# A change to a kernel

A Trainium2 kernel in raw Bass. Each change is traced through the code before it is run; then its result is given, and at the end why.

## The inputs

From the reference program:

~~~python
kernel_name = 'mk_prb_d1_jaxref_r2_11a9bf'
_drawn_inputs = setup_inputs
def setup_inputs(seed: int=0):
    np.random.seed(seed)
    _w = jnp.asarray
    def _L0_attn_setup():
        import jax, jax.numpy as jnp
        import numpy as np
        B, S, E = (2, 1024, 512)
        H, W_SIZE = (16, 128)
        D = E // H
        key = jax.random.key(seed)
        ks = jax.random.split(key, 7)
        std = 1.0 / np.sqrt(E)
        return {'x': jax.random.normal(ks[0], (B, S, E), dtype=jnp.float32), 'Wq': jax.random.normal(ks[1], (E, E), dtype=jnp.float32) * std, 'bq': jax.random.normal(ks[2], (E,), dtype=jnp.float32) * std, 'Wk': jax.random.normal(ks[3], (E, E), dtype=jnp.float32) * std, 'bk': jax.random.normal(ks[4], (E,), dtype=jnp.float32) * std, 'Wv': jax.random.normal(ks[5], (E, E), dtype=jnp.float32) * std, 'bv': jax.random.normal(ks[6], (E,), dtype=jnp.float32) * std}
    _L0_attn_in = _L0_attn_setup()
    def _L0_ffn_setup():
        import math
        import jax, jax.numpy as jnp
        import numpy as np
        CAPACITY_FACTOR = 1.25
        key = jax.random.key(seed)
        ks = jax.random.split(key, 5)
        B, S, H, F, E = (4, 2048, 512, 512, 32)
        scale_in = 1.0 / math.sqrt(H)
        scale_mid = 1.0 / math.sqrt(F)
        return {'x': jax.random.normal(ks[0], (B, S, H), dtype=jnp.float32), 'w_router': jax.random.normal(ks[1], (H, E), dtype=jnp.float32) * scale_in, 'w_gate': jax.random.normal(ks[2], (E, H, F), dtype=jnp.float32) * scale_in, 'w_up': jax.random.normal(ks[3], (E, H, F), dtype=jnp.float32) * scale_in, 'w_down': jax.random.normal(ks[4], (E, F, H), dtype=jnp.float32) * scale_mid}
    _L0_ffn_in = _L0_ffn_setup()
    _d = {'L0_attn_x': _L0_attn_in['x'], 'L0_attn_Wq': _L0_attn_in['Wq'], 'L0_attn_bq': _L0_attn_in['bq'], 'L0_attn_Wk': _L0_attn_in['Wk'], 'L0_attn_bk': _L0_attn_in['bk'], 'L0_attn_Wv': _L0_attn_in['Wv'], 'L0_attn_bv': _L0_attn_in['bv'], 'L0_ffn_w_router': _L0_ffn_in['w_router'], 'L0_ffn_w_gate': _L0_ffn_in['w_gate'], 'L0_ffn_w_up': _L0_ffn_in['w_up'], 'L0_ffn_w_down': _L0_ffn_in['w_down']}
    _x0 = _d['L0_attn_x']
    _d['L0_attn_x'] = jax.random.normal(jax.random.fold_in(jax.random.key(seed), 1), (8, 1024, 512), dtype=_x0.dtype)
    del _x0
    return _d
def setup_inputs(seed=0):
    import zlib
    import numpy as np
    out = dict(_drawn_inputs(seed))
    spreads = {}
    factors = {'L0_attn_Wq': 2.833, 'L0_attn_bq': 8.0, 'L0_attn_bk': 8.0, 'L0_attn_bv': 8.0}
    for name, (base, spread) in spreads.items():
        noise = np.random.default_rng([zlib.crc32(name.encode()), seed]).standard_normal(out[name].shape)
        drawn = base * np.exp(spread * noise) if base else spread * noise
        out[name] = jnp.asarray(drawn.astype(out[name].dtype))
    for name, factor in factors.items():
        out[name] = (out[name] * factor).astype(out[name].dtype)
    return out
~~~

## The kernel

This version passes the check below. Parts that the changes do not touch are left out, as marked.

~~~python
from contextlib import ExitStack
import numpy as np
import concourse.bass as bass
from concourse import mybir
ALU = mybir.AluOpType
ACT = mybir.ActivationFunctionType
F32 = mybir.dt.float32
F32R = mybir.dt.float32r
BF16 = mybir.dt.bfloat16
U32 = mybir.dt.uint32
I32 = mybir.dt.int32
P = 128
class Once:
    def __init__(self, engine):
        self.engine = engine
        self.passed = {}
    def wait_ge(self, sem, value):
        if value > self.passed.get(id(sem), 0):
            self.passed[id(sem)] = value
            self.engine.wait_ge(sem, value)
def build(nc, x, Wq, bq, Wk, bk, Wv, bv, w_router, w_gate, w_up, w_down, out):
    B, S, E = x.shape
    H = 16
    D = E // H
    CH = E // D
    HT = S // CH
    BAND = 128
    TOK = B * S
    NX, _, FF = w_gate.shape
    CAP = -(-5 * TOK // (4 * NX))
    SLOTS = NX * CAP
    KT = E // P
    QH = 4
    QT = QH * HT
    NQ = TOK // QT
    QB = H // QH
    NT = S // P
    NS = NQ * NT
    TT = P // CH
    TPQ = QT // P
    NTOK = TOK // P
# ... lines 42 to 48 stand in the diff
    RS = 4
    wide_of = [min(P, CAP - r * P) for r in range(NR)]
    HALF, LAST = E // 2, NR - 1
    assert wide_of[LAST] == P // 2
    SCALE = float(D) ** -0.5
    FAR = float(1 << 20)
    TERMS = ((0, 0), (0, 1), (1, 0))
    assert BAND == P and QT == 256 and TT == 8 and FF == E and E == 512
    x_rows = x.rearrange("b s e -> (b s) e")
# ... lines 58 to 64 stand in the diff
        first = max(T - 1, 0)
        return first, min(T + 2, NT) - first
    turn_list = [(s, jj) for s in range(NS) for jj in range(window(s % NT)[1])]
    turn_no = {key: n for n, key in enumerate(turn_list)}
    turned_count = {}
    moved = [0, 0]
# ... lines 71 to 84 stand in the diff
        def sb(name, shape, dt=F32, c=None):
            return (c or ctx).enter_context(nc.sbuf_tensor(name, shape, dt))
        def ps(name, shape):
            return ctx.enter_context(nc.psum_tensor(name, shape, F32))
        p_score = ps("p_score", [P, 2, 512])
        p_turn = ps("p_turn", [P, 2, 512])
        p_att = ps("p_att", [P, 512])
        p_proj = ps("p_proj", [P, 2, 512])
        p_misc = ps("p_misc", [P, 512])
        token_of = sb("token_of", [P, NR, NX], U32)
        gate_of = sb("gate_of", [P, NR, NX])
        half_row_of = sb("half_row_of", [P, NX], U32)
        which_half = sb("which_half", [P, 1])
        ident = sb("ident", [P, P])
        slot_of = sb("slot_of", [P, NTOK], U32)
        id_gate = sb("id_gate", [P, NTOK, 2])
        c1 = ctx.enter_context(ExitStack())
        def sb1(name, shape, dt=F32):
            return sb(name, shape, dt, c1)
        wt = sb1("wt", [P, 3, 2, KT, E], F32R)
        q_land = sb1("q_land", [96, CH, QT], F32R)
        ks = [sb1("ks0", [96, CH, QT], F32R)]
        stage = sb1("stage", [P, 2, KT, QT])
        bias_v = sb1("bias_v", [P, E])
        xt = sb1("xt", [P, 2, KT, QT], F32R)
        xn = sb1("xn", [P, TPQ, E])
        res = sb1("res", [P, XR, E])
        prob = sb1("prob", [P, SR, 3 * P])
        ks.append(sb1("ks1", [96, CH, QT], F32R))
        bias = sb1("bias", [P, 3, KT])
        wr = sb1("wr", [P, KT, NX])
        wr_parts = sb1("wr_parts", [P, KT, 2, NX], F32R)
        mask = sb1("mask", [P, CH, 3 * TT])
        qn = sb1("qn", [96, QT, CH], F32R)
        row_max = sb1("row_max", [P, 2, NT, QH])
        vsum = sb1("vsum", [P, 2, NT], F32R)
        far_pick = sb1("far_pick", [2 * NT, NT])
        ones2 = sb1("ones2", [P, 2])
        stats = sb1("stats", [P, TPQ, 6])
        moments = sb1("moments", [P, TPQ, 2])
        rstd = sb1("rstd", [P, TPQ])
        veps = sb1("veps", [P, TPQ])
        newton = sb1("newton", [P, TPQ])
        tri = sb1("tri", [P, P], BF16)
        ones_bf = sb1("ones_bf", [P, P], BF16)
        ex_iota = sb1("ex_iota", [P, NX])
        logitT = sb1("logitT", [2 * NX, QT])
        logit = sb1("logit", [P, TPQ, NX])
        logit_lo = sb1("logit_lo", [P, TPQ, NX])
        top = sb1("top", [P, TPQ, 8])
        top_i = sb1("top_i", [P, TPQ, 8], U32)
        top_f = sb1("top_f", [P, TPQ])
        ntop = sb1("ntop", [P, TPQ])
        expl = sb1("expl", [P, TPQ, NX])
        expsum = sb1("expsum", [P, TPQ])
        onehot = sb1("onehot", [P, 2, NX], BF16)
        seen = sb1("seen", [P, 2, NX], BF16)
        pos_junk = sb1("pos_junk", [P, TPQ, NX])
        pos = sb1("pos", [P, TPQ])
        rej = sb1("rej", [P, TPQ])
        slot_f = sb1("slot_f", [P, TPQ])
        probT = sb1("probT", [P, PR, QH * P])
        vn = sb1("vn", [P, 2, NT, P])
        attT = sb1("attT", [P, 4 * P])
        far_e = sb1("far_e", [P, 4 * P])
        neg_max = sb1("neg_max", [P, 2, NT, QH])
        e_out = sb1("e_out", [P, 2, NT, QH])
        row_sum = sb1("row_sum", [P, 2, NT, QH])
        den = sb1("den", [P, 2, NT, QH])
        rden = sb1("rden", [P, 2, NT, QH])
        n_out = sb1("n_out", [P, NT, QH])
# ... lines 156 to 162 stand in the diff
        tab_rows = q_land[0:NX, :, :].bitcast(F32).rearrange("n c t -> n (c t)")[:, 0:2 * NR * P]
        c1.close()
        xg = sb("xg", [P, 2, NR, E])
        wraw_first = sb("wraw_first", [P, RE, KT, FF])
        xe = [sb("xe0", [P, 2, KT, CAP], F32R)]
        wsplit_first = sb("wsplit_first", [P, RS - 1, 2, KT, FF], F32R)
        yb = sb("yb", [P, 2, NR, E])
        xe.append(sb("xe1", [P, 2, KT, CAP], F32R))
        wraw_rest = sb("wraw_rest", [P, RW - RE, KT, FF])
        wsplit_rest = sb("wsplit_rest", [P, 1, 2, KT, FF], F32R)
        sg = sb("sg", [P, 2, CAP])
        hid = sb("hid", [P, 2, KT, CAP])
        hparts = sb("hparts", [P, 2, KT, LAST * P], F32R)
        wraw = [wraw_first[:, i] for i in range(RE)] + [wraw_rest[:, i] for i in range(RW - RE)]
        wsplit = [wsplit_first[:, i] for i in range(RS - 1)] + [wsplit_rest[:, 0]]
        s_const, s_tab, s_bv, s_wr = sem("s_const"), sem("s_tab"), sem("s_bv"), sem("s_wr")
        s_wraw = [sem(f"s_wraw{i}") for i in range(3)]
        s_wturn, s_whi, s_wlo = sem("s_wturn"), sem("s_whi"), sem("s_wlo")
        s_pick, s_rsplit = sem("s_pick"), sem("s_rsplit")
        s_x = [sem(f"s_x{i}") for i in range(XR)]
        s_stats, s_mom, s_veps, s_seed = sem("s_stats"), sem("s_mom"), sem("s_veps"), sem("s_seed")
        s_newton, s_xn, s_resadd = sem("s_newton"), sem("s_xn"), sem("s_resadd")
        s_sum = [sem(f"s_sum{i}") for i in range(XR)]
        s_xnst = [sem(f"s_xnst{i}") for i in range(TPQ)]
        s_xturn, s_xhi, s_xlo = sem("s_xturn"), sem("s_xhi"), sem("s_xlo")
        s_proj, s_pout, s_phi, s_plo = sem("s_proj"), sem("s_pout"), sem("s_phi"), sem("s_plo")
        s_projv, s_vadd, s_vst = sem("s_projv"), sem("s_vadd"), sem("s_vst")
        s_q = [sem(f"s_q{i}") for i in range(3)]
        s_k = [[sem(f"s_k{i}{j}") for j in range(3)] for i in range(2)]
        s_v = [sem(f"s_v{i}") for i in range(2)]
        s_copy = sem("s_copy")
        s_logit, s_logT, s_logturn, s_route = sem("s_logit"), sem("s_logT"), sem("s_logturn"), sem("s_route")
        s_expl, s_place, s_scatter = sem("s_expl"), sem("s_place"), sem("s_scatter")
        s_score, s_masked, s_negm = sem("s_score"), sem("s_masked"), sem("s_negm")
        s_exp, s_eout, s_turn = sem("s_exp"), sem("s_eout"), sem("s_turn")
        s_turned = [sem("s_turned_act"), sem("s_turned_dve")]
        s_pv, s_att = sem("s_pv"), sem("s_att")
# ... lines 200 to 213 stand in the diff
        s_hhi, s_hlo, s_down, s_y = sem("s_hhi"), sem("s_hlo"), sem("s_down"), sem("s_y")
        ROUTE = 18
        R_LO, R_LOGIT, R_MAX, R_NTOP, R_IDX, R_TOPF, R_HOT, R_SEEN, R_POS, R_REJ, R_SLOTF, R_SLOT, R_GATE = (
            1, 2, 3, 5, 6, 8, 9, 11, 13, 15, 16, 17, 18)
        N_CONST = 27
        LAST_Q = NS - NT
        def xe_bank(n):
            return p_proj[:, (n + 1) % 2, :] if n < NR else p_misc[:]
        turn_banks = [p_turn[:, 0, :], p_turn[:, 1, :], p_score[:, 0, :], p_score[:, 1, :]]
        def wait_hi(w, i):
            if i < 2:
                w.wait_ge(s_first, 2 * i + 1)
            else:
                w.wait_ge(s_ehi, i - 1)
        def wait_lo(w, i):
            x_, which = divmod(i, 3)
            if i < 2:
                w.wait_ge(s_first, 2 * i + 2)
            elif which == 2:
                w.wait_ge(s_eloP, x_ + 1)
            else:
                w.wait_ge(s_eloD, 2 * (x_ - 1) + which + 1)
        def landing(q, which):
            return (q_land, s_q, 0, 1, 2) if which == 0 else (ks[q % 2], s_k[q % 2], 0, 2, 1)
        def wide(v):
            return v.unsqueeze(2).broadcast_to([P, 4 * QH, D])
        def cols(v):
            return v.rearrange("p (n d) -> p n d", d=D)
        def tg(v):
            return v.rearrange("p t g -> p (t g)")
        def pe_program(engine):
            w = Once(engine)
            e = engine
            def turn_weights(i):
                w.wait_ge(s_const, N_CONST)
                w.wait_ge(s_wraw[i], 32)
                src = raw_qkv[i].rearrange("p (t e) -> p t e", t=KT)
                for k in range(KT):
                    if i:
                        w.wait_ge(s_whi, KT * (i - 1) + k + 1)
                        w.wait_ge(s_wlo, KT * (i - 1) + k + 1)
# ... lines 255 to 447 left out
            def turn_table():
# ... lines 449 to 451 left out
                for r in range(NR):
# ... lines 453 to 456 left out
            def turn_xe(x_, r):
                wd = wide_of[r]
                n = NR * x_ + r
                w.wait_ge(s_xg[x_ % 2], 16 * NR * (x_ // 2 + 1))
                if x_ == 0:
                    w.wait_ge(s_vadd, TPQ * NQ)
                    w.wait_ge(s_token, 1)
# ... lines 464 to 474 left out
            def gate_up(x_, f):
                n = x_ * KT + f
                for which, bank, done in ((0, p_score, s_gate), (1, p_turn, s_up)):
                    i = 3 * x_ + which
                    split_done(i)
                    w.wait_ge(s_xehi, NR * (x_ + 1))
                    w.wait_ge(s_xelo, NR * (x_ + 1))
# ... lines 482 to 492 left out
            ybank = [p_proj[:, 0, :], p_proj[:, 1, :], p_att[:]]
            def down(x_):
                i = 3 * x_ + 2
                for r in range(NR):
                    wd = wide_of[r]
                    n = NR * x_ + r
                    if r == 0:
                        split_done(i)
                    if n >= 3:
                        w.wait_ge(s_y, n - 2)
                    elif n == 2:
                        w.wait_ge(s_att, 2 * NQ)
                    else:
                        w.wait_ge(s_xehi, NR)
                        w.wait_ge(s_xelo, NR)
                    if r == LAST:
                        for f in range(KT):
                            for h in range(2):
                                m = e.matmul(ybank[n % 3][h * wd:(h + 1) * wd, 0:HALF],
                                             hid[:, x_ % 2, f, r * P:r * P + wd],
                                             wraw[i % RW][:, f, h * HALF:(h + 1) * HALF],
                                             start=f == 0, stop=f == KT - 1, skip_group_check=True)
                    else:
                        for j in range(3 * KT):
# ... lines 517 to 519 left out
                            m = e.matmul(ybank[n % 3][:, :], hparts[:, a, f, r * P:(r + 1) * P],
# ... lines 521 to 558 left out
        def act_program(engine):
# ... lines 560 to 652 left out
            def attention_done():
# ... lines 654 to 667 left out
                for r in range(XR):
                    w.wait_ge(s_sum[r], 16 * (NTOK // XR))
# ... lines 670 to 685 left out
            def split_hi(i):
                w.wait_ge(s_ew[i % RW], 16 * (i // RW + 1))
                if i >= RS:
                    x_, which = divmod(i - RS, 3)
                    if which == 2:
                        w.wait_ge(s_down, NR * (x_ + 1))
# ... lines 692 to 694 left out
            def xe_hi(x_, r):
                wd = wide_of[r]
                w.wait_ge(s_xeT, NR * x_ + r + 1)
                if x_ >= 2:
                    w.wait_ge(s_up, KT * (x_ - 1))
                e.activation(xe[x_ % 2][:, 0, :, r * P:r * P + wd],
                             xe_bank(NR * x_ + r)[:, 0:KT * wd].rearrange("p (k t) -> p k t", k=KT), ACT.Copy).then_inc(s_xehi, 1)
            def silu_and_hi(x_, f):
# ... lines 703 to 708 left out
                w.wait_ge(s_down, NR * x_)
                e.activation(hparts[:, 0, f, :], hid[:, x_ % 2, f, 0:LAST * P], ACT.Copy).then_inc(s_hhi, 1)
# ... lines 711 to 745 left out
        def dve_program(engine):
            w = Once(engine)
            e = engine
            def norm_stats(tt):
                j, r = tt % TPQ, tt % XR
                w.wait_ge(s_x[r], 16 * (tt // XR + 1))
                w.wait_ge(s_xn, tt - TPQ + 1)
                e.bn_stats(stats[:, j, :], res[:, r, :]).then_inc(s_stats, 1)
                w.wait_ge(s_stats, tt + 1)
                e.bn_aggr(moments[:, j, :], stats[:, j, :]).then_inc(s_mom, 1)
            def norm_scale(q):
                w.wait_ge(s_mom, TPQ * (q + 1))
                w.wait_ge(s_newton, 12 * q)
                e.tensor_scalar(veps[:], moments[:, :, 1], 1e-5, None, ALU.add).then_inc(s_veps, 1)
                w.wait_ge(s_veps, q + 1)
                w.wait_ge(s_xn, TPQ * q)
                e.tensor_scalar(rstd[:].bitcast(I32), veps[:].bitcast(I32), -0.5, float(0x5F3759DF), ALU.mult,
                                ALU.add).then_inc(s_seed, 1)
            def layer_norm(tt):
# ... lines 765 to 770 left out
                e.tensor_scalar(xn[:, j, :], res[:, tt % XR, :], moments[:, j, 0:1], rstd[:, j:j + 1], ALU.subtract,
                                ALU.mult).then_inc(s_xn, 1)
# ... lines 773 to 789 left out
            def v_add(q, t):
# ... lines 791 to 793 left out
                e.tensor_tensor(stage_v[:, t, :], p_proj[:, t, :], bias_v[:], ALU.add).then_inc(s_vadd, 1)
            def logits(q):
# ... lines 796 to 800 left out
                e.tensor_tensor(logit[:], both[:, :, 0, :], logit_lo[:], ALU.add).then_inc(s_route, 1)
            def choose(q):
# ... lines 803 to 808 left out
                e.tensor_scalar(ntop[:], top[:, :, 0], -1.0, None, ALU.mult).then_inc(s_route, 1)
# ... lines 810 to 819 left out
            def place(q):
# ... lines 821 to 823 left out
                if q:
                    e.tensor_tensor(seen[:, new, :], seen[:, 1 - new, :], onehot[:, 0, :],
                                    ALU.add).then_inc(s_route, 1)
# ... lines 827 to 829 left out
                e.tensor_tensor(seen[:, new, :], seen[:, new, :], onehot[:, 1, :], ALU.add).then_inc(s_route, 1)
                w.wait_ge(s_place, q + 1)
                for t in range(TPQ):
                    e.tensor_tensor_reduce(pos_junk[:, t], onehot[:, t, :], p_misc[:, t * NX:(t + 1) * NX], 1.0, 0.0,
                                           ALU.mult, ALU.add, pos[:, t:t + 1]).then_inc(s_route, 1)
                w.wait_ge(s_route, base + R_POS + TPQ - 1)
                e.tensor_scalar(rej[:], pos[:], float(CAP), FAR, ALU.is_gt, ALU.mult).then_inc(s_route, 1)
                e.scalar_tensor_tensor(out=slot_f[:], in0=top_f[:], scalar=float(CAP), in1=pos[:], op0=ALU.mult,
                                       op1=ALU.add).then_inc(s_route, 1)
                w.wait_ge(s_route, base + R_SLOTF)
                e.scalar_tensor_tensor(out=slot_of[:, tiles], in0=slot_f[:], scalar=-1.0, in1=rej[:], op0=ALU.add,
                                       op1=ALU.add).then_inc(s_route, 1)
# ... lines 842 to 850 left out
            def masked(s, g):
# ... lines 852 to 861 left out
                if g == 0 and q >= 2:
                    w.wait_ge(s_norm, 8 * (q - 1))
                e.tensor_tensor_reduce(
                    prob[:, slot, 0:CH * wd].rearrange("p (t c) -> p c t", c=CH),
                    p_score[:, g % 2, 0:CH * wd].rearrange("p (c t) -> p c t", c=CH),
                    mask[:, :, m_lo:m_lo + wd], 1.0, 0.0, ALU.mult, ALU.max,
# ... lines 868 to 874 left out
            def far_weigh(s):
# ... lines 876 to 881 left out
                w.wait_ge(s_norm, 4 * h)
                e.tensor_tensor(cols(far_e[:]), cols(p_misc[:]), wide(eo), ALU.mult).then_inc(s_fare, 1)
                w.wait_ge(s_dsum, 2 * h + 2)
                e.reciprocal(tg(rden[:, par, four, :]), tg(den[:, par, four, :])).then_inc(s_den, 1)
            def far_add(s):
# ... lines 887 to 889 left out
                e.tensor_tensor(far_e[:], p_misc[:], far_e[:], ALU.add).then_inc(s_add, 1)
# ... lines 891 to 926 left out
            def table_out():
                w.wait_ge(s_tabturn, 1)
                for r in range(NR):
                    e.tensor_copy(token_of[:, r, :], p_proj[:, 0, 2 * r * NX:(2 * r + 1) * NX])
                    e.tensor_copy(gate_of[:, r, :], p_proj[:, 0, (2 * r + 1) * NX:(2 * r + 2) * NX])
                e.tensor_scalar(half_row_of[:], p_proj[:, 0, 2 * LAST * NX:(2 * LAST + 1) * NX], 2.0, which_half[:, 0:1],
                                ALU.mult, ALU.add).then_inc(s_token, 1)
            def attention_done():
                w.wait_ge(s_score, NS * QH)
                w.wait_ge(s_exp, NS * 2)
                w.wait_ge(s_turn, len(turn_list))
                w.wait_ge(s_projv, TPQ * NQ)
                w.wait_ge(s_logit, NQ)
                w.wait_ge(s_place, NQ)
                w.wait_ge(s_scatter, 16 * NTOK)
                w.wait_ge(s_vsum, NQ)
                w.wait_ge(s_vturn, NQ)
                w.wait_ge(s_copy, 4 * NQ)
                for r in range(XR):
                    w.wait_ge(s_sum[r], 16 * (NTOK // XR))
                for j in range(TPQ):
                    w.wait_ge(s_xnst[j], 16 * NQ)
                w.wait_ge(s_vst, 16 * NQ)
                w.wait_ge(s_pv, NS)
            def split_lo(i):
                x_, which = divmod(i, 3)
                if which == 2:
                    return
                wait_hi(w, i)
                e.tensor_tensor(wsplit[i % RS][:, 1], wraw[i % RW], wsplit[i % RS][:, 0].bitcast(F32),
                                ALU.subtract).then_inc(s_eloD, 1)
            def xe_lo(x_, r):
                wd = wide_of[r]
                hi = xe[x_ % 2][:, 0, :, r * P:r * P + wd]
                w.wait_ge(s_xehi, NR * x_ + r + 1)
                e.tensor_tensor(xe[x_ % 2][:, 1, :, r * P:r * P + wd],
                                xe_bank(NR * x_ + r)[:, 0:KT * wd].rearrange("p (k t) -> p k t", k=KT), hi.bitcast(F32),
                                ALU.subtract).then_inc(s_xelo, 1)
            def hidden(x_, f):
                n = x_ * KT + f
                w.wait_ge(s_silu, n + 1)
                w.wait_ge(s_up, n + 1)
                w.wait_ge(s_down, NR * (x_ - 1))
                e.tensor_tensor(hid[:, x_ % 2, f], sg[:, n % 2], p_turn[:, n % 2, 0:CAP],
                                ALU.mult).then_inc(s_hid, 1)
                w.wait_ge(s_hhi, n + 1)
                e.tensor_tensor(hparts[:, 1, f, :], hid[:, x_ % 2, f, 0:LAST * P], hparts[:, 0, f, :].bitcast(F32),
                                ALU.subtract).then_inc(s_hlo, 1)
            ybank = [p_proj[:, 0, :], p_proj[:, 1, :], p_att[:]]
            def y_out(x_):
                for r in range(NR):
# ... lines 978 to 987 stand in the diff
                norm_stats(tt)
            norm_scale(0)
            for tt in range(TPQ):
                layer_norm(tt)
            weights_lo(0)
            for tt in range(TPQ):
                x_lo(tt)
            weights_lo(1)
            weights_lo(2)
            split_router()
            for tt in range(TPQ, 2 * TPQ):
                norm_stats(tt)
            norm_scale(1)
            for tt in range(TPQ, 2 * TPQ):
                layer_norm(tt)
            for t in range(TPQ):
                v_add(0, t)
            for tt in range(TPQ, 2 * TPQ):
                x_lo(tt)
            logits(0)
            choose(0)
            place(0)
            for pair in range(2):
                masked(0, 2 * pair)
                masked(0, 2 * pair + 1)
            for s in range(LAST_Q + 2):
                step(s)
            table_out()
            for s in range(LAST_Q + 2, NS - 1):
                step(s)
            xe_lo(0, 0)
            step(NS - 1)
            xe_lo(0, 1)
            xe_lo(0, 2)
            step(NS)
            step(NS + 1)
            attention_done()
            for x_ in range(NX):
                for which in range(3):
                    i = 3 * (x_ + 1) + which
                    if which == 1:
# ... lines 1029 to 1035 left out
        def pool_program(engine):
# ... lines 1037 to 1080 left out
            def newton_steps(q):
                w.wait_ge(s_seed, q + 1)
                n = 12 * q
                for _ in range(3):
                    w.wait_ge(s_newton, n)
                    e.tensor_tensor(newton[:], rstd[:], rstd[:], ALU.mult).then_inc(s_newton, 1)
                    w.wait_ge(s_newton, n + 1)
                    e.tensor_tensor(newton[:], newton[:], veps[:], ALU.mult).then_inc(s_newton, 1)
                    w.wait_ge(s_newton, n + 2)
                    e.tensor_scalar(newton[:], newton[:], -0.5, 1.5, ALU.mult, ALU.add).then_inc(s_newton, 1)
                    w.wait_ge(s_newton, n + 3)
                    e.tensor_tensor(rstd[:], rstd[:], newton[:], ALU.mult).then_inc(s_newton, 1)
                    n += 4
            def residual(tt):
                w.wait_ge(s_xn, tt + 1)
                e.tensor_tensor(res[:, tt % XR, :], res[:, tt % XR, :], xn[:, tt % TPQ, :],
                                ALU.add).then_inc(s_resadd, 1)
            def scatter_slots(q):
                w.wait_ge(s_route, ROUTE * q + R_GATE)
                w.wait_ge(s_tab, 16)
                for tt in range(q * TPQ, (q + 1) * TPQ):
                    e.indirect_dma_start(
                        out=slot_table[:, :], out_offset=bass.IndirectOffsetOnAxis(ap=slot_of[:, tt:tt + 1], axis=0),
                        in_=id_gate[:, tt, :], in_offset=None, bounds_check=SLOTS - 1,
                        oob_is_err=False).then_inc(s_scatter, 16)
# ... lines 1106 to 1108 left out
                w.wait_ge(s_pout, n + 1)
                e.tensor_copy(hi.bitcast(F32R), lo).then_inc(s_phi, 1)
                w.wait_ge(s_phi, n + 1)
                e.tensor_tensor(lo.bitcast(F32R), lo, hi, ALU.subtract).then_inc(s_plo, 1)
            def copy_q(q, j):
                for half in range(2):
                    w.wait_ge(s_q[half], 128 * (q + 1))
                w.wait_ge(s_q[2], 16 * (q + 1))
                if q:
                    w.wait_ge(s_score, ((q - 1) * NT + 2 * j + 2) * QH)
                cut = slice(j * 2 * TT, (j + 1) * 2 * TT)
                src = q_land[:].bitcast(F32).rearrange("p c (g t) -> p g t c", g=QH)
                dst = qn[:].rearrange("p (g t) c -> p g t c", g=QH)
                e.tensor_copy(dst[:, :, cut, :], src[:, :, cut, :]).then_inc(s_copy, 1)
            def denominators(s):
                q, T = divmod(s, NT)
                h, par, t0 = s // 4, q % 2, (T // 4) * 4
                four = slice(t0, t0 + 4)
                total = tg(den[:, par, four, :])
                w.wait_ge(s_eout, s + 1)
                w.wait_ge(s_den, h)
                e.tensor_tensor(total, tg(n_out[:, four, :]), tg(e_out[:, par, four, :]),
                                ALU.mult).then_inc(s_dsum, 1)
                w.wait_ge(s_dsum, 2 * h + 1)
                e.tensor_tensor(total, total, tg(row_sum[:, par, four, :]), ALU.add).then_inc(s_dsum, 1)
            def normalize(s):
                q, T = divmod(s, NT)
                h, par, t0 = s // 4, q % 2, (T // 4) * 4
                b, qd = divmod(q, QB)
                w.wait_ge(s_add, h + 1)
                w.wait_ge(s_den, h + 1)
                if qd == 0:
                    if b:
                        for t in range(t0, t0 + 4):
                            w.wait_ge(s_store[t], 16 * b)
                    else:
                        w.wait_ge(s_whi, 3 * KT)
                        w.wait_ge(s_wlo, 3 * KT)
                for_t = ao[:, t0:t0 + 4, qd * P:(qd + 1) * P].rearrange("p t (g d) -> p t g d", d=D)
                tiles = far_e[:].rearrange("p (t g d) -> p t g d", t=4, g=QH)
                rd = rden[:, par, t0:t0 + 4, :]
# ... lines 1150 to 1163 stand in the diff
                if T in (3, 7) and q < NQ:
                    denominators(s)
                if ahead and T < 3:
                    for f in range(2 * (T % 2), 2 * (T % 2) + 2):
                        stage_split(q + 1, T // 2, f)
                if ahead and T in (3, 4):
                    stage_split(q + 1, 1, T - 1)
                if ahead and T >= 4:
                    copy_q(q + 1, T - 4)
                if T == 4 and ahead:
                    scatter_slots(q + 1)
                if q + 2 < NQ:
                    if T == 3:
                        newton_steps(q + 2)
                    if T == 7:
                        residual((q + 2) * TPQ)
                if T == 0 and 0 < q < NQ - 1:
# ... lines 1181 to 1187 stand in the diff
                if x_ >= 2:
                    w.wait_ge(s_xeT, NR * (x_ - 1))
                for r in range(NR):
                    wd = wide_of[r]
                    e.indirect_dma_start(
# ... lines 1193 to 1211 stand in the diff
                w.wait_ge(s_copy, 4 * NQ)
                for half in range(2):
                    w.wait_ge(s_k[(NQ - 1) % 2][half], 128 * (NQ // 2))
                e.tensor_copy(wsplit[i][:, 0], wraw[i]).then_inc(s_first, 1)
            def first_lo(i):
                w.wait_ge(s_first, 2 * i + 1)
                e.tensor_tensor(wsplit[i][:, 1], wraw[i], wsplit[i][:, 0].bitcast(F32),
                                ALU.subtract).then_inc(s_first, 1)
            def split_lo(i):
                x_, which = divmod(i, 3)
                if which != 2:
                    return
                wait_hi(w, i)
                e.tensor_tensor(wsplit[i % RS][:, 1], wraw[i % RW], wsplit[i % RS][:, 0].bitcast(F32),
                                ALU.subtract).then_inc(s_eloP, 1)
            def scatter_y(x_):
                for r in range(LAST):
                    w.wait_ge(s_y, NR * x_ + r + 1)
                    e.indirect_dma_start(
# ... lines 1231 to 1243 stand in the diff
            for which in range(2):
                for f in range(KT):
                    stage_split(0, which, f)
            newton_steps(1)
            for j in range(4):
                copy_q(0, j)
            for tt in range(TPQ, 2 * TPQ):
                residual(tt)
            scatter_slots(0)
            for s in range(LAST_Q + 1):
                step(s)
            first_hi(0)
            step(LAST_Q + 1)
            first_lo(0)
            step(LAST_Q + 2)
            for j in range(TPQ):
                w.wait_ge(s_xnst[j], 16 * NQ)
            gather_x(0)
            step(LAST_Q + 3)
            first_hi(1)
            step(LAST_Q + 4)
            first_lo(1)
            step(LAST_Q + 5)
            gather_x(1)
# ... lines 1268 to 1283 stand in the diff
            w = Once(engine)
            e = engine
            def load_x(tt):
                r = tt % XR
                if tt >= XR:
                    w.wait_ge(s_sum[r], 16 * (tt // XR))
                e.dma_start(res[:, r, :], x_rows[tt * P:(tt + 1) * P, :]).then_inc(s_x[r], 16)
# ... lines 1291 to 1297 stand in the diff
                dst, landed, hi_row, lo_row, _ = landing(q, which)
                w.wait_ge(s_plo, 2 * KT * q + KT * which + 2 * half + 2)
                if which == 0:
                    w.wait_ge(s_copy, 4 * q)
                elif q >= 2:
                    w.wait_ge(s_score, (q - 1) * NT * QH)
                for part, row in ((0, hi_row), (1, lo_row)):
                    for c4 in range(4):
                        e.dma_start(
                            dst[row * D:(row + 1) * D, 8 * half + c4:8 * half + c4 + 5:4, :].bitcast(F32),
                            stage[c4 * D:(c4 + 1) * D, part, 2 * half:2 * half + 2, :],
                        ).then_inc(landed[half], 16)
            def double(q, which):
                dst, landed, hi_row, _, again = landing(q, which)
                n = q + 1 if which == 0 else q // 2 + 1
                for half in range(2):
                    w.wait_ge(landed[half], 128 * n)
                e.dma_start(dst[again * D:(again + 1) * D, :, :].bitcast(F32),
                            dst[hi_row * D:(hi_row + 1) * D, :, :].bitcast(F32)).then_inc(landed[2], 16)
            def store_v(q):
                w.wait_ge(s_vadd, TPQ * (q + 1))
                e.dma_start(v_rows[q * QT:(q + 1) * QT, :].rearrange("(t p) e -> p t e", p=P),
                            stage_v[:]).then_inc(s_vst, 16)
            def fetch_v(q):
                w.wait_ge(s_vst, 16 * (q + 1))
                if q >= 2:
                    w.wait_ge(s_pv, (q - 1) * NT)
                    w.wait_ge(s_vsum, q - 1)
                heads = v_rows[q * QT:(q + 1) * QT, :].rearrange("(g t) (c d) -> g (t c) d", g=QH, d=D)
# ... lines 1327 to 1347 stand in the diff
                if ahead:
                    if T == 2:
                        double(q + 1, 0)
                    if T == 6:
                        double(q + 1, 1)
                    if T == 7:
                        fetch_v(q + 1)
                if ahead:
                    if T < 3:
                        move(q + 1, T // 2, T % 2)
                    if T == 4:
                        move(q + 1, 1, 1)
                    if T == 6:
                        store_v(q + 1)
                if T == 7 and q + 2 < NQ:
                    norm_out((q + 2) * TPQ)
                if T == 0 and 0 < q < NQ - 1:
                    norm_out((q + 1) * TPQ + 1)
# ... lines 1366 to 1373 stand in the diff
                    before, kind = divmod(i - RW, 3)
                    wait_hi(w, i - RW)
                    wait_lo(w, i - RW)
                    if kind == 2:
                        w.wait_ge(s_down, NR * (before + 1))
                src = (w_gate, w_up, w_down)[which]
                e.dma_start(wraw[i % RW], src[x_].rearrange("(k p) f -> p k f", p=P)).then_inc(s_ew[i % RW], 16)
            for tt in range(TPQ):
                load_x(tt)
            for i, (wm, bm) in enumerate(((Wq, bq), (Wk, bk), (Wv, bv))):
                e.dma_start(raw_qkv[i].rearrange("p (t e) -> p t e", t=KT),
                            wm.rearrange("(t p) e -> p t e", p=P)).then_inc(s_wraw[i], 16)
                e.dma_start(bias[:, i, :], bm.rearrange("(t p) -> p t", p=P),
                            allow_slow_non_contiguous=True).then_inc(s_wraw[i], 16)
            e.dma_start(bias_v[:], bv.unsqueeze(0).broadcast_to([P, E])).then_inc(s_bv, 16)
            e.dma_start(wr[:], w_router.rearrange("(k p) n -> p k n", p=P)).then_inc(s_wr, 16)
            w.wait_ge(s_const, N_CONST)
            e.dma_start(slot_table.rearrange("(p n) two -> p (n two)", p=P),
                        prob[:, 0, 0:2 * SLOTS // P]).then_inc(s_tab, 16)
            for tt in range(TPQ):
                norm_out(tt)
                load_x(tt + TPQ)
            for half in range(2):
                move(0, 0, half)
            double(0, 0)
            for half in range(2):
                move(0, 1, half)
            double(0, 1)
            store_v(0)
            w.wait_ge(s_wlo, KT)
            fetch_v(0)
            for tt in range(TPQ, 2 * TPQ):
                norm_out(tt)
                load_x(tt + TPQ)
            for s in range(NS - 1):
                step(s)
                if s == LAST_Q - 1:
                    w.wait_ge(s_projv, TPQ * NQ)
                    for i in range(2):
                        load_w(i)
                if s == LAST_Q:
# ... lines 1415 to 1418 left out
                    e.dma_start(tab_rows[:, 2 * CAP:2 * NR * P], slots[:, 2 * LAST * P:2 * CAP]).then_inc(s_tabin, 16)
# ... lines 1420 to 1427 left out
            for s in range(NS + 1, LAST_STEP):
# ... lines 1429 to 1431 left out
            for p2 in range(2):
                w.wait_ge(s_ys[p2], 16 * NR * (NX // 2))
            for t in range(NT):
                w.wait_ge(s_store[t], 16 * B)
# ... lines 1436 to 1453 left out
def kernel(**inputs):
# ... lines 1455 to 1458 left out
    for name in _INS:
        a = np.ascontiguousarray(inputs[name])
        arrays[f"in_{name}"] = a
        args.append(nc.dram_tensor(f"in_{name}", a.shape, mybir.dt.from_np(a.dtype), kind="ExternalInput").ap())
    shape = inputs["L0_attn_x"].shape
    out = nc.dram_tensor("out_x", shape, F32, kind="ExternalOutput").ap()
# ... lines 1465 to 1467 left out
~~~

## The check

Each version is built for the chip and then run in the instruction-level simulator with its race detector on. The run must end, and the outputs must be finite and agree with the reference within bounds. A version can fail by a data race, a semaphore race, a deadlock, NaN or inf, wrong values, a read of memory that it has not written, or a refusal by the build. The simulator fills memory that was never written with NaN and refuses most reads of bytes that still belong to an earlier tile.

## Change 1, to the kernel above

~~~diff
--- before.py
+++ after.py
@@ -42,7 +42,6 @@
     XR = 2
     PR = 8
     SR = 8
-    LR = 3
     NR = -(-CAP // P)
     RW = 6
     RE = 4
@@ -58,7 +57,6 @@
     out_rows = out.rearrange("b s e -> (b s) e")
     out_half_rows = out.rearrange("b s (h e) -> (b s h) e", h=2)
     xn_rows = nc.dram_tensor("xn_rows", [TOK, E], F32, kind="Internal").ap()
-    sum_rows = nc.dram_tensor("sum_rows", [TOK, E], F32, kind="Internal").ap()
     v_rows = nc.dram_tensor("v_rows", [TOK, E], F32, kind="Internal").ap()
     slot_table = nc.dram_tensor("slot_table", [SLOTS, 2], F32, kind="Internal").ap()
     def window(T):
@@ -71,14 +69,13 @@
     for s_, jj_ in turn_list:
         moved[jj_ == 1] += 1
         turned_count[s_, jj_] = moved[jj_ == 1]
-    late_add_at, late_load_at = {}, {}
+    add_rows_at = {}
     for b_ in range(B):
         for t_ in range(NT):
-            after = (6, 7, 8, 9, 10, 11, 14, 15)[t_] if b_ < B - 1 else 6 + t_
-            late_add_at[(b_ * QB + QB - 1) * NT + after] = b_ * NT + t_
-    for step_, tt_ in late_add_at.items():
-        late_load_at[step_ - 2] = tt_
-    LAST_STEP = max(late_add_at) + 2
+            after = (6, 7, 8, 9, 10, 11, 14, 15)[t_] if b_ < B - 1 else 9
+            add_rows_at.setdefault((b_ * QB + QB - 1) * NT + (min(after, 6) if t_ < 4 and b_ == B - 1 else after),
+                                   []).append(b_ * NT + t_)
+    LAST_STEP = max(add_rows_at) + 1
     with ExitStack() as ctx:
         def sem(name):
             return ctx.enter_context(nc.semaphore(name))
@@ -156,7 +153,6 @@
         far_rows = sb1("far_rows", [2 * NT, 2, P], F32R)
         far_pick_r = sb1("far_pick_r", [2 * NT, NT], F32R)
         ao = sb1("ao", [P, NT, E])
-        late = sb1("late", [P, LR, E])
         stage_v = sb1("stage_v", [P, TPQ, E])
         raw_qkv = [vn[:].rearrange("p a t c -> p (a t c)"), ao[:, 0:4, :].rearrange("p t e -> p (t e)"),
                    ao[:, 4:8, :].rearrange("p t e -> p (t e)")]
@@ -200,14 +196,11 @@
         s_vsum, s_vsplit, s_vturn, s_frow = sem("s_vsum"), sem("s_vsplit"), sem("s_vturn"), sem("s_frow")
         s_far, s_fare, s_dsum, s_den, s_fin, s_add, s_norm = (sem(n) for n in (
             "s_far", "s_fare", "s_dsum", "s_den", "s_fin", "s_add", "s_norm"))
-        s_late = [sem(f"s_late{i}") for i in range(LR)]
-        s_resdone = sem("s_resdone")
         s_store = [sem(f"s_store{i}") for i in range(NT)]
         s_tabin, s_tabturn, s_token = sem("s_tabin"), sem("s_tabturn"), sem("s_token")
         s_ew = [sem(f"s_ew{i}") for i in range(RW)]
         s_first, s_ehi, s_eloD, s_eloP = sem("s_first"), sem("s_ehi"), sem("s_elo_dve"), sem("s_elo_pool")
         s_xg = [sem(f"s_xg{i}") for i in range(2)]
-        s_yb = [sem(f"s_yb{i}") for i in range(2)]
         s_ys = [sem(f"s_ys{i}") for i in range(2)]
         s_xeT, s_xehi, s_xelo = sem("s_xe_turn"), sem("s_xe_hi"), sem("s_xe_lo")
         s_gate, s_up, s_silu, s_hid = sem("s_gate"), sem("s_up"), sem("s_silu"), sem("s_hid")
@@ -978,10 +971,9 @@
                     n = NR * x_ + r
                     part = slice(0, HALF if r == LAST else E)
                     w.wait_ge(s_down, n + 1)
-                    w.wait_ge(s_yb[x_ % 2], 16 * NR * (x_ // 2 + 1))
-                    e.scalar_tensor_tensor(out=yb[:, x_ % 2, r, part], in0=ybank[n % 3][:, part],
-                                           scalar=gate_of[:, r, x_:x_ + 1], in1=yb[:, x_ % 2, r, part],
-                                           op0=ALU.mult, op1=ALU.add).then_inc(s_y, 1)
+                    w.wait_ge(s_ys[x_ % 2], 16 * NR * (x_ // 2))
+                    e.tensor_scalar(yb[:, x_ % 2, r, part], ybank[n % 3][:, part], gate_of[:, r, x_:x_ + 1], None,
+                                    ALU.mult).then_inc(s_y, 1)
             w.wait_ge(s_const, N_CONST)
             e.tensor_copy(far_pick_r[:], far_pick[:]).then_inc(s_pick, 1)
             for tt in range(TPQ):
@@ -1150,14 +1142,13 @@
                 for t in range(4):
                     e.tensor_tensor(for_t[:, t], tiles[:, t], rd[:, t].unsqueeze(2).broadcast_to([P, QH, D]),
                                     ALU.mult).then_inc(s_norm, 1)
-            def late_add(s):
-                if s not in late_add_at:
-                    return
-                tt = late_add_at[s]
-                r, t = tt % LR, tt % NT
-                w.wait_ge(s_late[r], 16 * (tt // LR + 1))
-                w.wait_ge(s_norm, 8 * (tt // NT) * QB + 8 * (QB - 1) + (4 if t < 4 else 8))
-                e.tensor_tensor(ao[:, t, :], ao[:, t, :], late[:, r, :], ALU.add).then_inc(s_resdone, 1)
+            def add_rows(s):
+                for tt in add_rows_at.get(s, ()):
+                    t = tt % NT
+                    w.wait_ge(s_sum[tt % XR], 16 * (tt // XR + 1))
+                    w.wait_ge(s_norm, 8 * (tt // NT) * QB + 8 * (QB - 1) + (4 if t < 4 else 8))
+                    e.dma_start(out_rows[tt * P:(tt + 1) * P, :], ao[:, t, :],
+                                accum_op=ALU.add).then_inc(s_store[t], 16)
             def step(s):
                 q, T = divmod(s, NT)
                 ahead = q + 1 < NQ
@@ -1181,7 +1172,7 @@
                     residual((q + 1) * TPQ + 1)
                 if T == 1 and 0 < q <= NQ or T == 5 and q < NQ:
                     normalize(s - 2)
-                late_add(s)
+                add_rows(s)
             def gather_x(x_):
                 w.wait_ge(s_token, 1)
                 w.wait_ge(s_projv, TPQ * NQ)
@@ -1193,19 +1184,6 @@
                         out=xg[0:wd, x_ % 2, r, :], out_offset=None, in_=xn_rows[:, :],
                         in_offset=bass.IndirectOffsetOnAxis(ap=token_of[0:wd, r, x_:x_ + 1], axis=0),
                         bounds_check=TOK - 1, oob_is_err=False).then_inc(s_xg[x_ % 2], 16)
-            def gather_base(x_):
-                w.wait_ge(s_token, 1)
-                if x_ >= 2:
-                    w.wait_ge(s_ys[x_ % 2], 16 * NR * (x_ // 2))
-                for r in range(LAST):
-                    e.indirect_dma_start(
-                        out=yb[:, x_ % 2, r, :], out_offset=None, in_=out_rows[:, :],
-                        in_offset=bass.IndirectOffsetOnAxis(ap=token_of[:, r, x_:x_ + 1], axis=0),
-                        bounds_check=TOK - 1, oob_is_err=False).then_inc(s_yb[x_ % 2], 16)
-                e.indirect_dma_start(
-                    out=yb[:, x_ % 2, LAST, 0:HALF], out_offset=None, in_=out_half_rows[:, :],
-                    in_offset=bass.IndirectOffsetOnAxis(ap=half_row_of[:, x_:x_ + 1], axis=0),
-                    bounds_check=2 * TOK - 1, oob_is_err=False).then_inc(s_yb[x_ % 2], 16)
             def first_hi(i):
                 w.wait_ge(s_ew[i], 16)
                 w.wait_ge(s_score, LAST_Q * QH)
@@ -1231,13 +1209,13 @@
                         out=out_rows[:, :],
                         out_offset=bass.IndirectOffsetOnAxis(ap=token_of[:, r, x_:x_ + 1], axis=0),
                         in_=yb[:, x_ % 2, r, :], in_offset=None, bounds_check=TOK - 1,
-                        oob_is_err=False).then_inc(s_ys[x_ % 2], 16)
+                        oob_is_err=False, compute_op=ALU.add).then_inc(s_ys[x_ % 2], 16)
                 w.wait_ge(s_y, NR * (x_ + 1))
                 e.indirect_dma_start(
                     out=out_half_rows[:, :],
                     out_offset=bass.IndirectOffsetOnAxis(ap=half_row_of[:, x_:x_ + 1], axis=0),
                     in_=yb[:, x_ % 2, LAST, 0:HALF], in_offset=None, bounds_check=2 * TOK - 1,
-                    oob_is_err=False).then_inc(s_ys[x_ % 2], 16)
+                    oob_is_err=False, compute_op=ALU.add).then_inc(s_ys[x_ % 2], 16)
             newton_steps(0)
             for tt in range(TPQ):
                 residual(tt)
@@ -1268,16 +1246,15 @@
             for s in range(LAST_Q + 6, NS + 1):
                 step(s)
             split_lo(2)
+            gather_x(2)
             for s in range(NS + 1, LAST_STEP):
                 step(s)
             for t in range(NT):
                 w.wait_ge(s_store[t], 16 * B)
-            gather_base(0)
             for x_ in range(NX):
                 if x_ + 2 < NX:
                     gather_x(x_ + 2)
                 if x_ + 1 < NX:
-                    gather_base(x_ + 1)
                     split_lo(3 * x_ + 5)
                 scatter_y(x_)
         def sp_program(engine):
@@ -1291,7 +1268,7 @@
             def norm_out(tt):
                 j, r = tt % TPQ, tt % XR
                 w.wait_ge(s_resadd, tt + 1)
-                e.dma_start(sum_rows[tt * P:(tt + 1) * P, :], res[:, r, :]).then_inc(s_sum[r], 16)
+                e.dma_start(out_rows[tt * P:(tt + 1) * P, :], res[:, r, :]).then_inc(s_sum[r], 16)
                 w.wait_ge(s_xn, tt + 1)
                 e.dma_start(xn_rows[tt * P:(tt + 1) * P, :], xn[:, j, :]).then_inc(s_xnst[j], 16)
             def move(q, which, half):
@@ -1327,21 +1304,6 @@
                 for g in range(QH):
                     e.dma_start(vn[:, q % 2, :, g * D:(g + 1) * D],
                                 heads[g].rearrange("(n p) d -> p n d", p=P)).then_inc(s_v[q % 2], 16)
-            def late_load(s):
-                if s not in late_load_at:
-                    return
-                tt = late_load_at[s]
-                r = tt % LR
-                w.wait_ge(s_sum[tt % XR], 16 * (tt // XR + 1))
-                w.wait_ge(s_resdone, tt - LR + 1)
-                e.dma_start(late[:, r, :], sum_rows[tt * P:(tt + 1) * P, :]).then_inc(s_late[r], 16)
-            def late_store(s):
-                if s not in late_add_at:
-                    return
-                tt = late_add_at[s]
-                t = tt % NT
-                w.wait_ge(s_resdone, tt + 1)
-                e.dma_start(out_rows[tt * P:(tt + 1) * P, :], ao[:, t, :]).then_inc(s_store[t], 16)
             def step(s):
                 q, T = divmod(s, NT)
                 ahead = q + 1 < NQ
@@ -1366,8 +1328,6 @@
                 if T == 0 and 0 < q < NQ - 2:
                     for tt in range((q + 2) * TPQ, (q + 3) * TPQ):
                         load_x(tt)
-                late_store(s - 1)
-                late_load(s)
             def load_w(i):
                 x_, which = divmod(i, 3)
                 if i >= RW:
~~~

### Trace

1. The diff in order.
 - `LR`, `sum_rows`, `late`, `s_late`, `s_resdone` and `s_yb` go.
 - The schedule becomes `add_rows_at`, with a new `LAST_STEP`.
 - `y_out` becomes a `tensor_scalar` into `yb`, waiting on `s_ys`.
 - `late_add` becomes `add_rows`, a Pool DMA accumulating `ao` into `out_rows`.
 - `gather_base` goes, and `scatter_y` gains `compute_op=ALU.add`.
 - Pool gains `gather_x(2)` after `split_lo(2)`.
 - `norm_out` writes `out_rows`, and SP loses `late_load` and `late_store`.

2. Schedule. With B=8, S=1024, QT=256: NQ=32, NT=8, NS=256, QB=4. For b<7 the steps are `(4b+3)*8+after`, with after 6 to 15. For b=7, t<4 gives 248+6=254 and t>=4 gives 248+9=257. `LAST_STEP` is 258. Pool runs `range(257, 258)`, so step 257 is issued and `add_rows(257)` is reached. No row tile is dropped.

3. Could `add_rows` wait on Pool's own later work? For b=0, t=0, step 30: `s_norm >= 24+4 = 28`. `normalize(s-2)` at q=3, T=5 brings the count to 28, one step earlier. For t=4, step 34: 32 is needed, and `normalize` at step 33 gives it. For b=7, t=4, step 257: 8*28+24+8=256, given by `normalize(255)`, which stands before `add_rows(s)` in the same step. No self-wait remains.

4. Is the base in `out_rows` before the accumulate? `norm_out(tt)` writes it with `s_sum[r]` += 16, and `add_rows` waits `s_sum[tt % XR] >= 16 * (tt // XR + 1)`. For tt=0 that is 16; for tt=63, `s_sum[1] >= 512`. A slot is reloaded only after its earlier sum has landed, so the totals cannot be mixed. The Trainium skill (DMA page) demands the semaphore wait before an accumulate on the same bytes, and this is it. It also places accumulate on GpSimd's queue, where this one is issued; source and destination are both F32.

5. Is `ao` kept until read? The next batch's `normalize` at qd==0 waits `s_store[t] >= 16*b` for its four tiles. The increments now come from `add_rows`, one per batch per t, eight in all, matching the final `16 * B`.

6. Could `scatter_y` accumulate too early? Pool waits for every `s_store[t] >= 128` before the expert loop, so both earlier writers of each row have landed. Do expert scatters overlap? Each token receives one `slot_of` entry from `top_f` and `pos`, so a filled token row belongs to one slot. The initial fill of the slot table is in left-out lines; the verdict does not rest on it.

7. `yb`. The new operation reads one PSUM bank and a pointer scalar and writes SBUF, which VectorE may do. `yb` is no longer read before it is written. For x_=0 and 1 the wait is 0; for x_=2, `s_ys[0] >= 48`, the three scatters of expert 0. For x_=31, `s_ys[1] >= 720`, the fifteen earlier odd experts. First use falls on old `res` and `prob` bytes (about 104448 to 116736 within the phase); DVE's `attention_done` waits `s_sum`, `s_exp` and `s_turn` first. This slot reuse is ordered.

8. The added `gather_x(2)`. Its waits are `s_token >= 1`, `s_projv >= 64` and `s_xeT >= NR*(2-1) = 3`. It issues three gathers into `xg[:, 0, 0..2, :]`, each `s_xg[0]` += 16. DVE's order puts `xe_lo(0, 2)` before `step(NS)`, so turning expert 0 belongs before that step; nothing printed makes it wait for Pool's step 257. No cycle is visible.

9. How many times is expert 2 gathered? The expert loop still reads `for x_ in range(NX): if x_ + 2 < NX: gather_x(x_ + 2)`. At x_=0 this calls `gather_x(2)` again. The printed Pool calls are therefore 0, 1, 2, then 2, 3, 4 up to 31. Expert 2 is gathered twice.

10. Does anything order the second call after the first? Between them Pool runs step 257 and waits on `s_store[t]`. Nowhere does Pool wait on `s_xg[0]`. The second call repeats `s_xeT >= 3`, already met. Both write the same `xg[:, 0]` bytes. The DMA page of the Trainium skill says that descriptors on one engine and queue may finish their writes out of order and that nothing orders the 16 engines, so being on the same Pool queue does not close it.

11. And the reader? PE's `turn_xe(2, r)` waits `s_xg[0] >= 16*3*(1+1) = 96`. Expert 0 gives 48 and the first `gather_x(2)` takes it to 96. PE may then read `xg[:, 0]` while the second call is still writing it. The second call's only protection, `s_xeT >= 3`, covers expert 0's reads; expert 2's reads would need 9. The read and the write are unordered. With both calls in flight, increments of either can also fill the 96.

12. Later counts. The second call takes `s_xg[0]` to 144. `turn_xe(4, r)` waits for 48*3=144, which is met before `gather_x(4)` has landed anything. That gather waits only for `s_xeT >= 9`. PE can turn expert 2's rows as expert 4's, or read during the write. At x_=30 the wait is 768 while the real total is 816, so the one-call surplus lasts over every even expert. The odd side is unaffected.

13. Weighing. The accumulates are ordered by `s_sum`, `s_norm` and `s_store`. The duplicated gather occurs on every schedule. It first makes two unordered writes of `xg[:, 0]`, then a PE read unordered with the second. The ambiguous semaphore count is a close second, and wrong rows for expert 4 follow if the run goes on. The forecast is a data race on `xg`.

Verdict before the run: it fails with a data race (chance of passing: 4 in 100).

### Result

The version failed with a data race.

~~~text
RaceCondition: Single-core race (core 0)
READ(xg) without proper synchronization with prior op WRITE(xg) that updates s_xg0 to 112, but this READ only waited on s_xg0 >= 96. The prior op is SDMA packets on SWDGE queue 0 (qPoolDynamic) engines 0,1,2,3,4,5,6,7,8,9,10,11,12,13,14,15 (#137 on engine 0).
Prior Instruction I-37833 :  PL DMACopy out=[dt.float32@xg_set:[[3072, 128], [1, 512]]] in=[dt.float32@xn_rows_set:[[512, 8192], [1, 512]], dt.uint32@token_of_set+2:[[96, 128], [1, 1]], R[Pool_val_8191_37831]] queue=qPoolDynamic mode=Copy oob_is_err=False cce_op=AluOpType.bypass single_packet=False ant_dge_precooked=False  update:S[s_xg0]+=16
Current Instruction I-16221 :  PE Matmult wait:S[s_xg0]>=96 out=[dt.float32@p_misc_set:[[512, 128], [1, 128]]] in=[dt.float32@ident_set:[[128, 128], [1, 128]], dt.float32@xg_set:[[3072, 128], [1, 128]]] start_tensor_calc=True stop_tensor_calc=True is_transpose=True tile_size=(128, 128) tile_position=(0, 0) 
~~~

## Trying a fix

Steps 9 to 11 found it. Write I-37833 takes `s_xg0` to 112, which is 48 + 48 + 16: the first gather of the second `gather_x(2)`. Read I-16221 waits for 96, expert 2's proper total. The repair must issue expert 2 once while keeping its early call.

~~~diff
--- before.py
+++ after.py
@@ -1253,5 +1253,5 @@
                 w.wait_ge(s_store[t], 16 * B)
             for x_ in range(NX):
-                if x_ + 2 < NX:
+                if 0 < x_ < NX - 2:
                     gather_x(x_ + 2)
                 if x_ + 1 < NX:
~~~

Pool now gathers 0, 1 and 2 before the loop and 3 to 31 inside it, each once. Even experts add 48 each to `s_xg[0]`, so `turn_xe(4)` waits for 144 and expert 30 for 768, the real total. `gather_x(3)` keeps its place and its wait `s_xeT >= 6`. The early call's waits were met in the failing run. The remaining risk is a hidden fault in the accumulating scatters into `out_rows` or the new first write of `yb`; their printed waits look sufficient. Chance of passing: 87 in 100.

The patched version passed the check.

The run confirms that issuing expert 2's gather once ends the race, and that the accumulating scatters and the new first write of `yb` satisfy the check; the patched version was not run on a chip. This cures the fault: only the repeated call goes, with no wait added and the early call kept. Dropping the added `gather_x(2)` would also leave one call, but give up that part of the change. The tries' numbers hold.

## Why change 1 failed

The rule comes from the code and the message: a read must be ordered against every write of its bytes, and a threshold does not vouch for a write issued after those that it counts. Before the change the loop alone gathered expert 2, once, so PE's threshold counted all of that expert's writes.

On a chip the repeated call for expert 2 fetches the same rows. The surplus 48 is worse: `turn_xe(4, r)` waits for 144, which is reached without `gather_x(4)`, so PE may take stale rows. The code settles that this order is missing; how often it bites is not run. The Trainium skill's DMA page gives completion semaphores as the only ordering between DMAs.

The trace in hindsight. The forecast was right. Step 9 decided it by listing the calls 0, 1, 2, then 2, 3, 4. Steps 10 and 11 carried it to the reported read. Step 9 holds, and so do the unordered read of step 11 and the arithmetic of step 12. Step 10 passes over what Pool's wait on `s_store` gives: the accumulates of step 257 are issued on the same Pool queue after the first call, all 16 engines post their completion, and each engine's increment lands only after that engine's earlier writes. The full count can therefore order the second call after the first, so the two calls in flight of step 11 and the two unordered writes of step 13 are not shown. The reported read does not need them, since nothing orders it against the second call.

Step 6 leaned on left-out routing and table lines; step 8 inferred PE's order from DVE's. The patched version's pass settles that the accumulates and the early gather satisfy the simulator. The two unordered writes in step 13 are not in the message. The surplus count of step 12 is absent from the patched version.

To carry over. When a prefetch call is hoisted ahead of a loop, list the loop's own calls by index and recount the semaphore: a repeated index adds a write that the reader's threshold does not count, and leaves every later threshold on that semaphore short by one call.
